# A change to a kernel

A Trainium2 kernel in Tile for eight cores. Each change is traced through the code before it is run; then its result is given, and at the end why.

## The inputs

From the reference program:

~~~python
kernel_name = 'mk_perceiver_d1_seqx_r4_db39cf'
~~~

The reference program's inputs, by name, type and shape, before any split over the cores:

~~~text
x: bfloat16 [1, 256, 1024]
ctx_4096: bfloat16 [1, 4096, 1024]
L0_xattn_Wq: bfloat16 [1024, 4096]
L0_xattn_Wk: bfloat16 [1024, 512]
L0_xattn_Wv: bfloat16 [1024, 512]
L0_xattn_Wo: bfloat16 [4096, 1024]
L0_attn_qkv_w: bfloat16 [12288, 1024]
L0_attn_out_w: bfloat16 [1024, 4096]
L0_attn_gate_w: bfloat16 [4096, 1024]
L0_attn_norm_w: bfloat16 [4096]
L0_ffn_A: bfloat16 [4, 16, 1024]
L0_ffn_B: bfloat16 [4, 1024, 16]
L0_ffn_Wr: bfloat16 [4, 1024]
~~~

## The kernel

This version passes the check below.

~~~python
import math
import numpy as np
import ml_dtypes
import concourse.bass as bass
from concourse import mybir
BF = mybir.dt.bfloat16
F32 = mybir.dt.float32
ACT = mybir.ActivationFunctionType
ALU = mybir.AluOpType
CORES = ("core_a", "core_b", "hbm")
def input_shard_spec():
    return {
        "ctx_4096": (None, CORES, None),
        "L0_xattn_Wq": (None, CORES),
        "L0_xattn_Wo": (CORES, None),
        "L0_attn_qkv_w": (CORES, None),
        "L0_attn_out_w": (None, CORES),
        "L0_attn_gate_w": (CORES, None),
        "L0_attn_norm_w": (CORES,),
    }
def _decay_table():
    H = 32
    base = 1.0 / 2.0 ** (8.0 / H)
    factor = 1.0 - 1 / (32 - 1 + 1e-05) + 1e-05
    slope = base ** (np.arange(H) + 1.0) * factor
    f = np.arange(256)
    diff = f[None, :] - np.arange(128)[:, None]
    d = 0.125 * np.where(diff >= 0, np.exp(-slope[:, None, None] * np.maximum(diff, 0)), 0.0)
    d = d.reshape(8, 4, 128, 2, 128).transpose(0, 2, 3, 1, 4).reshape(8, 128, 1024)
    return np.ascontiguousarray(d).astype(ml_dtypes.bfloat16)
def kernel(tc, ins, outs):
    nc = tc.nc
    x = ins["x"][0]
    ctx = ins["ctx_4096"][0]
    Wq, Wk, Wv, Wo = (ins["L0_xattn_" + n] for n in ("Wq", "Wk", "Wv", "Wo"))
    qkv_w, out_w, gate_w, norm_w = (ins["L0_attn_" + n] for n in ("qkv_w", "out_w", "gate_w", "norm_w"))
    A, B, Wr = (ins["L0_ffn_" + n] for n in ("A", "B", "Wr"))
    out = outs[0][0]
    cbf = np.zeros((128, 256), np.float32)
    cbf[:, :128] = np.eye(128)
    cbf[:, 128:] = 1.0
    cst_bf = nc.inline_tensor(cbf.astype(ml_dtypes.bfloat16), name="cst_bf")
    a = np.arange(128)
    cst_m = nc.inline_tensor(((a[:, None] % 16 == a[None, :] % 16) * 0.125).astype(np.float32), name="cst_m")
    cst_d = nc.inline_tensor(_decay_table(), name="cst_d")
    from contextlib import ExitStack
    with ExitStack() as es:
        E = es.enter_context
        pool = E(tc.sbuf_pool(name="main", bufs=1))
        pp = E(tc.sbuf_pool(name="pt", bufs=8))
        sm = E(tc.sbuf_pool(name="small", bufs=1))
        phase = ExitStack()
        bank = [phase.enter_context(tc.psum_pool(name="pa", bufs=8))]
        def T(name, shape, dt=BF, p=None, tag=None):
            return (p or pool).tile(shape, dt, name=name, tag=tag or name)
        def PT():
            return bank[0].tile([128, 1024], BF, name="t", tag="t")
        def PF():
            return bank[0].tile([128, 512], F32, name="t", tag="t")
        E(tc.manual_schedule(engines={mybir.EngineType.PE, mybir.EngineType.Activation, mybir.EngineType.DVE, mybir.EngineType.Pool}))
        pid = nc.gpsimd.partition_id()
        cb = T("cb", [128, 256])
        xs = T("xs", [128, 2, 1024], tag="xs")
        cx = T("cx", [128, 4, 1024])
        wk = T("wk", [128, 8, 512])
        wv = T("wv", [128, 8, 512])
        wkg = T("wkg", [128, 8, 128])
        wvg = T("wvg", [128, 8, 128])
        wq = T("wq", [128, 8, 512])
        wo = T("wo", [128, 4, 1024])
        X = [None if j in (0, 1, 3, 4) else T("X%d" % j, [128, 64, 32]) for j in range(8)]
        ow = T("ow", [128, 8, 512])
        nw = T("nw", [128, 4])
        dt_ = T("dt", [128, 2, 4, 128])
        mm = T("mm", [128, 128], F32)
        aw = T("aw", [72, 1024])
        bnat = T("bnat", [128, 8, 64])
        xown = [T("xown%d" % t, [128, 128]) for t in range(2)]
        cr = ctx.rearrange("(p k) c -> p k c", k=4)
        wkr = Wk.rearrange("(k p) n -> p k n", p=128)
        wvr = Wv.rearrange("(k p) n -> p k n", p=128)
        nc.sync.dma_start(out=cx[:, 0, :], in_=cr[:, 0, :])
        nc.scalar.dma_start(out=cb[:], in_=cst_bf[:, :])
        nc.sync.dma_start(out=cx[:, 1, :], in_=cr[:, 1, :])
        nc.scalar.dma_start(out=cx[:, 2, :], in_=cr[:, 2, :])
        nc.sync.dma_start(out=cx[:, 3, :], in_=cr[:, 3, :])
        for i in range(4):
            (nc.scalar, nc.sync)[i % 2].dma_start(out=wk[:, 2 * i : 2 * i + 2, :], in_=wkr[:, 2 * i : 2 * i + 2, :])
        nc.sync.dma_start(out=xs[:], in_=x.rearrange("(t p) c -> p t c", t=2))
        for i in range(2):
            nc.sync.dma_start(out=wv[:, 4 * i : 4 * i + 4, :], in_=wvr[:, 4 * i : 4 * i + 4, :])
        nc.sync.dma_start(out=wq[:], in_=Wq.rearrange("(k p) n -> p k n", p=128))
        warm = sm.tile([128, 1], F32, name="warm")
        nc.vector.memset(warm[:], 0.0)
        wz = T("wz", [128, 512], tag="oS")
        nc.vector.memset(wz[:], 0.0)
        f = PF()
        for _ in range(6):
            nc.tensor.matmul(f[:], lhsT=wz[:, 0:128], rhs=wz[:], start=True, stop=True)
        nc.scalar.activation(out=warm[:], in_=warm[:], func=ACT.Exp)
        g = pid // 2
        gs = nc.gpsimd.snap(g * 128)
        nc.gpsimd.tensor_copy(out=wkg[:], in_=wk[:, :, bass.ds(gs, 128)])
        JS = (2, 0, 1, 3, 4, 5, 6, 7)
        SYNC = mybir.DependencyInfo(mybir.DependencyClass.Sync, mybir.DependencyReason.DATA)
        def late(o, i, after, eng=nc.sync):
            d = eng.dma_start(out=o, in_=i)
            tc.add_manual_dep(d.ins, after.ins.name, SYNC, reason="bulk loads behind the exchanges of K and V")
        def load_x(j, after):
            for J in range(4):
                c = 128 * j + 32 * J
                late(X[j][32 * J : 32 * J + 32, 0:48, :], qkv_w[:, c : c + 32].rearrange("(B a) e -> a B e", a=32), after)
        def loads_after_k(after):
            late(wo[:], Wo.rearrange("(h p) n -> p h n", p=128), after)
            load_x(2, after)
        def loads_after_v(after):
            pid_sp = nc.sync.partition_id()
            late(aw[0:64, :], A.rearrange("e r c -> (e r) c"), after)
            late(aw[64:68, :], Wr[:, :], after)
            late(aw[68:72, :], Wr[:, :], after)
            for j in JS[1:]:
                load_x(j, after)
            for t in range(2):
                late(xown[t][:], x[bass.ds(pid_sp * 16 + 128 * t, 16), :].rearrange("p (j n) -> j p n", j=8), after)
            late(mm[:], cst_m[:, :], after)
            for j in JS:
                for J in range(4):
                    c = 128 * j + 32 * J
                    late(X[j][32 * J : 32 * J + 32, 48:64, :], gate_w[:, c : c + 32].rearrange("(B a) e -> a B e", a=32), after)
            with nc.allow_non_contiguous_dma(reason="512 gains"):
                late(nw[:], norm_w.rearrange("(h p) -> p h", p=128), after)
            late(dt_[:].rearrange("p k h f -> p (k h f)"), cst_d[bass.ds(pid_sp, 1), :, :].rearrange("o p f -> p (o f)"), after)
            owr = out_w.rearrange("(k p) n -> p k n", p=128)
            for k in range(4):
                late(ow[:, 2 * k : 2 * k + 2, :], owr[:, 2 * k : 2 * k + 2, :], after)
            for e in range(4):
                late(bnat[:, :, e * 16 : e * 16 + 16], B[e].rearrange("(k p) r -> p k r", p=128), after)
            for h in range(4):
                for J in range(4):
                    c = 128 * h + 32 * J
                    late(Xo[32 * J : 32 * J + 32, h], out_w[:, c : c + 32].rearrange("(B a) e -> a B e", a=32), after)
        ident = cb[:, 0:128]
        ones = cb[:, 128:256]
        mhalf = T("mhalf", [128, 1], F32, sm)
        nc.gpsimd.memset(mhalf[:], -0.5)
        kb = T("kb", [128, 8, 512])
        vb = T("vb", [128, 8, 4, 128])
        kr = T("kr", [128, 8, 512])
        vr = T("vr", [128, 8, 512])
        pair = lambda name, shape, dt=BF, tag=None: [T("%s%d" % (name, t), shape, dt, tag=tag and "%s%d" % (tag, t)) for t in range(2)]
        y1 = pair("y1_", [128, 8, 128], tag="y")
        y1r = pair("y1r", [128, 8, 128])
        ho = pair("ho", [128, 8, 16])
        hT = pair("hT", [128, 8, 8, 16])
        y2 = pair("y2_", [128, 8, 128], tag="y")
        y2r = pair("y2r", [128, 8, 128])
        ss = pair("ss", [128, 8], F32)
        ssr = pair("ssr", [128, 8], F32)
        ex = pair("ex", [128, 72], F32)
        exr = pair("exr", [16, 8, 72], F32)
        fo = pair("fo", [128, 128])
        far = [T("far%d" % k, [128, 8 if k == 0 else 4, 128]) for k in range(3)]
        cc = E(
            tc.collective(
                replica_groups=[list(range(8))],
                shared_outs=[kr[:], vr[:]] + [b[t][:] for b in (y1r, hT, y2r, ssr, exr) for t in range(2)] + [f[:] for f in far],
                sems=15,
            )
        )
        def xchg(k, dst, src, **kw):
            inc = cc.remote_dma_broadcast_einops(dst, src, remote_sem=cc.sems[k], **kw)
            cc.wait_inc(cc.sems[k], inc, acquire=[dst])
        def ln_stats(src, n):
            st = sm.tile([128, 2, 6], F32, name="st%d" % n)
            mv = sm.tile([128, 2], F32, name="mv%d" % n)
            rs = sm.tile([128, 1], F32, name="rs%d" % n)
            for h in range(2):
                nc.vector.bn_stats(out=st[:, h, :], in_=src[:, h * 512 : h * 512 + 512])
            nc.vector.bn_aggr(out=mv[:], in_=st[:].rearrange("p a b -> p (a b)"))
            nc.vector.tensor_scalar(out=rs[:], in0=mv[:, 1:2], scalar1=1e-5, scalar2=None, op0=ALU.add)
            nc.gpsimd.tensor_tensor(out=rs[:], in0=rs[:], in1=mhalf[:], op=ALU.pow)
            return mv, rs
        def ln_apply(src, dst, mv, rs):
            nc.vector.tensor_scalar(out=dst, in0=src, scalar1=mv[:, 0:1], scalar2=rs[:], op0=ALU.subtract, op1=ALU.mult)
        xn = T("xn", [128, 2, 1024], tag="xn")
        xT = T("xT", [128, 8, 2, 128], tag="xT")
        cT = T("cT", [128, 8, 4, 128], tag="cT")
        for k in range(4):
            tp = PT()
            for j in range(8):
                nc.tensor.transpose(tp[:, j * 128 : j * 128 + 128], cx[:, k, j * 128 : j * 128 + 128], ident)
            (nc.scalar.copy if k % 2 else nc.vector.tensor_copy)(out=cT[:, :, k, :], in_=tp[:].rearrange("p (j n) -> p j n", j=8))
        ln = [ln_stats(xs[:, t, :], t) for t in range(2)]
        nc.gpsimd.tensor_copy(out=wvg[:], in_=wv[:, :, bass.ds(gs, 128)])
        ks = [PF() for _ in range(4)]
        def k_mm(gi, j):
            nc.tensor.matmul(ks[gi][:], lhsT=wk[:, j, gi * 128 : gi * 128 + 128], rhs=cT[:, j].rearrange("p k n -> p (k n)"), start=j == 0, stop=j == 7)
        for j in range(4):
            for gi in range(4):
                k_mm(gi, j)
        for gi in range(4):
            for j in range(4, 8):
                k_mm(gi, j)
            nc.vector.tensor_copy(out=kb[:, 2 * gi, :], in_=ks[gi][:])
            nc.scalar.copy(out=kb[:, 2 * gi + 1, :], in_=ks[gi][:])
        xchg(0, kr[:], kb[:], rearrange="R p S f -> S p R f")
        loads_after_k(cc.last_trigger)
        for t in range(2):
            ln_apply(xs[:, t, :], xn[:, t, :], *ln[t])
        vb2 = vb[:].rearrange("p (g u) k d -> p g u k d", u=2)
        def v_rows(k):
            f = PF()
            for j in range(8):
                nc.tensor.matmul(f[:], lhsT=cT[:, j, k, :], rhs=wv[:, j, :], start=j == 0, stop=j == 7)
            fv = f[:].rearrange("p (g d) -> p g d", g=4)
            nc.vector.tensor_copy(out=vb2[:, :, 0, k, :], in_=fv)
            nc.scalar.copy(out=vb2[:, :, 1, k, :], in_=fv)
        for k in range(3):
            v_rows(k)
        for t in range(2):
            tp = PT()
            for j in range(8):
                nc.tensor.transpose(tp[:, j * 128 : j * 128 + 128], xn[:, t, j * 128 : j * 128 + 128], ident)
            (nc.scalar.copy if t % 2 else nc.vector.tensor_copy)(out=xT[:, :, t, :], in_=tp[:].rearrange("p (j n) -> p j n", j=8))
        v_rows(3)
        xchg(1, vr[:], vb[:].rearrange("p s k d -> p s (k d)"), rearrange="R p S f -> S p R f")
        Xo = T("Xo", [128, 4, 32, 32], tag="kb")
        X01 = T("X01", [128, 2, 64, 32], tag="vb")
        X[0:2] = [X01[:, j] for j in range(2)]
        X34 = T("X34", [128, 2, 64, 32], tag="wq")
        X[3:5] = [X34[:, j] for j in range(2)]
        v_sent = cc.last_trigger
        loads_after_v(v_sent)
        qT = T("qT", [128, 2, 4, 128])
        for u in range(2):
            f = PF()
            for h in range(2):
                for j in range(8):
                    nc.tensor.matmul(f[:, h * 256 : h * 256 + 256], lhsT=wq[:, j, (2 * u + h) * 128 : (2 * u + h) * 128 + 128], rhs=xT[:, j].rearrange("p t n -> p (t n)"), start=j == 0, stop=j == 7)
            (nc.scalar.copy, nc.vector.tensor_copy)[u](out=qT[:, :, 2 * u : 2 * u + 2, :].rearrange("p t h n -> p h t n"), in_=f[:].rearrange("p (h t n) -> p h t n", h=2, t=2))
        kl = T("kl", [128, 256])
        vl = T("vl", [128, 256])
        f = PF()
        for j in range(8):
            nc.tensor.matmul(f[:, 0:256], lhsT=wkg[:, j, :], rhs=xT[:, j].rearrange("p t n -> p (t n)"), start=j == 0, stop=j == 7)
        nc.vector.tensor_copy(out=kl[:], in_=f[:, 0:256])
        f = PF()
        for t in range(2):
            for j in range(8):
                nc.tensor.matmul(f[:, t * 128 : t * 128 + 128], lhsT=xT[:, j, t, :], rhs=wvg[:, j, :], start=j == 0, stop=j == 7)
        nc.vector.tensor_copy(out=vl[:], in_=f[:, 0:256])
        ktiles = [(kl, kl[:, t * 128 : t * 128 + 128], vl[:, t * 128 : t * 128 + 128]) for t in range(2)]
        for k in range(4):
            for r in range(8):
                ktiles.append((kr, kr[:, r, k * 128 : k * 128 + 128], vr[:, r, k * 128 : k * 128 + 128]))
        NK = len(ktiles)
        scale = 1.0 / math.sqrt(128.0)
        phase.close()
        phase = ExitStack()
        po = E(tc.psum_pool(name="po", bufs=1, side="right", reuse_waits="tile"))
        bank[0] = E(tc.psum_pool(name="pm", bufs=1, side="right", reuse_waits="tile"))
        ps = phase.enter_context(tc.psum_pool(name="ps", bufs=3, reuse_waits="tile"))
        o = [PF(), po.tile([128, 512], F32, name="o1")]
        pts = []
        acc = pair("acc", [128, 3, 1024])
        NP = NK // 2
        GROUPS = ((nc.vector, (0, 3, 4, 6, 7)), (nc.vector, (9, 10, 12, 13, 15)), (nc.gpsimd, (1, 2, 5, 8, 11, 14)))
        def scores(n):
            t, i = divmod(n, NP)
            s = ps.tile([128, 1024], F32, name="s", tag="s")
            for u in range(2):
                nc.tensor.matmul(s[:, u * 512 : u * 512 + 512], lhsT=ktiles[2 * i + u][1], rhs=qT[:, t].rearrange("p h n -> p (h n)"), start=True, stop=True)
            p = pp.tile([128, 1024], BF, name="p", tag="p")
            nc.scalar.activation(out=p[:], in_=s[:], func=ACT.Exp, scale=scale)
            pts.append(p)
        def sums(n):
            t, i = divmod(n, NP)
            for k, (eng, members) in enumerate(GROUPS):
                if i in members[1:]:
                    first = i == members[1]
                    eng.tensor_add(out=acc[t][:, k, :], in0=pts[t * NP + members[0]][:] if first else acc[t][:, k, :], in1=pts[n][:])
        def av(n):
            t, i = divmod(n, NP)
            for u in range(2):
                nc.tensor.matmul(o[t][:], lhsT=ktiles[2 * i + u][2], rhs=pts[n][:, u * 512 : u * 512 + 512], start=i == 0 and u == 0, stop=i == NP - 1 and u == 1)
        wT = [T("wT%d" % k, [128, 2, 2048], tag=g) for k, g in enumerate(("cx", "cT", "wk", "wv"))]
        def w_cols(j, n0, n1):
            return wT[j // 2][:, j % 2, n0:n1]
        TRANSPOSES = [(j, k) for j in JS for k in range(3)] + [(j, 3) for j in JS] + [(8 + h, k) for h in range(4) for k in range(2)]
        nblk = 0
        def blocks(n):
            nonlocal nblk
            for j, k in TRANSPOSES[nblk : nblk + n]:
                if j < 8:
                    src, dst = X[j][:, 16 * k : 16 * k + 16, :], w_cols(j, 512 * k, 512 * k + 512)
                else:
                    src, dst = Xo[:, j - 8, 16 * k : 16 * k + 16, :], owT[:, j - 8, 512 * k : 512 * k + 512]
                nc.vector.transpose(dst, src.rearrange("p b e -> p (b e)"))
            nblk += n
        ENG = (mybir.EngineType.PE, mybir.EngineType.Activation, mybir.EngineType.DVE, mybir.EngineType.Pool, mybir.EngineType.SP)
        def in_range(sums, n):
            ok = sm.tile([128, 4], F32, name="ok%d" % n)
            okb = sm.tile([128, 1], BF, name="okb%d" % n)
            nc.vector.tensor_scalar(out=ok[:], in0=sums, scalar1=1e-18, scalar2=None, op0=ALU.is_ge)
            nc.vector.scalar_tensor_tensor(out=ok[:], in0=sums, scalar=1e18, in1=ok[:], op0=ALU.is_le, op1=ALU.mult)
            nc.vector.tensor_reduce(out=okb[:], in_=ok[:], axis=mybir.AxisListType.X, op=ALU.min)
            return okb
        def exact(q, dst):
            mx = pp.tile([128, 1024], BF, name="p", tag="p")[:, 0:512]
            sd = T("sd", [128, 3, 512], F32, tag="acc0")
            mb = T("mb", [128, 512], F32, tag="xs")
            mq8 = sm.tile([128, 4], BF, name="mq8", tag="mq8")
            def each(body):
                for t in range(2):
                    body(kl[:, t * 128 : t * 128 + 128], vl[:, t * 128 : t * 128 + 128])
                with tc.For_i(0, 4096, 128) as i:
                    body(kr[:].rearrange("p r f -> p (r f)")[:, bass.ds(i, 128)], vr[:].rearrange("p r f -> p (r f)")[:, bass.ds(i, 128)])
            def score(kap):
                f = PF()
                nc.tensor.matmul(f[:], lhsT=kap, rhs=q, start=True, stop=True)
                return f
            def pass_max(kap, vap):
                nc.vector.tensor_max(out=mx, in0=score(kap)[:], in1=mx)
            def pass_sum(kap, vap):
                nc.vector.tensor_sub(out=sd[:, 0, :], in0=score(kap)[:], in1=mb[:])
                p = pp.tile([128, 1024], BF, name="p", tag="p")
                nc.scalar.activation(out=p[:, 0:512], in_=sd[:, 0, :], func=ACT.Exp, scale=scale)
                for n, w in ((1, vap), (2, ones)):
                    f = PF()
                    nc.tensor.matmul(f[:], lhsT=w, rhs=p[:, 0:512], start=True, stop=True)
                    nc.vector.tensor_add(out=sd[:, n, :], in0=f[:], in1=sd[:, n, :])
            nc.vector.memset(mx, -3.0e38)
            each(pass_max)
            tp = PT()
            for c in range(4):
                nc.tensor.transpose(tp[:, c * 128 : c * 128 + 128], mx[:, c * 128 : c * 128 + 128], ident)
            nc.vector.tensor_reduce(out=mq8[:], in_=tp[:, 0:512].rearrange("p (c k) -> p c k", c=4), axis=mybir.AxisListType.X, op=ALU.max)
            f = PF()
            for c in range(4):
                nc.tensor.matmul(f[:, c * 128 : c * 128 + 128], lhsT=mq8[:, c : c + 1].to_broadcast([128, 128]), rhs=ident, start=True, stop=True)
            nc.vector.tensor_copy(out=mb[:], in_=f[:])
            nc.vector.memset(sd[:, 1:3, :], 0.0)
            each(pass_sum)
            nc.vector.reciprocal(out=sd[:, 2, :], in_=sd[:, 2, :])
            nc.vector.tensor_mul(out=dst, in0=sd[:, 1, :], in1=sd[:, 2, :])
        oS = pair("oS", [128, 512])
        oT = pair("oT", [128, 4, 128])
        rl = [sm.tile([128, 4], F32, name="rl%d" % t) for t in range(2)]
        rb = [sm.tile([128, 4], BF, name="rb%d" % t) for t in range(2)]
        def row_sums(t):
            l = PF()
            srcs = [acc[t][:, k, :] for k in range(3)] + [pts[t * NP + NP - 1][:]]
            for n, src in enumerate(srcs):
                for c in range(8):
                    nc.tensor.matmul(l[:, n * 8 + c : n * 8 + c + 1], lhsT=src[:, c * 128 : c * 128 + 128], rhs=ones[:, 0:1], start=True, stop=True)
            nc.vector.tensor_reduce(out=rl[t][:], in_=l[:, 0:32].rearrange("p (n h) -> p h n", h=4), axis=mybir.AxisListType.X, op=ALU.add)
            with nc.allow_low_precision("weights in bf16"):
                nc.vector.reciprocal(out=rb[t][:], in_=rl[t][:])
            okb[t] = in_range(rl[t][:], t)
        def normalise(t):
            R = PF()
            for h in range(4):
                nc.tensor.matmul(R[:, h * 128 : h * 128 + 128], lhsT=rb[t][:, h : h + 1].to_broadcast([128, 128]), rhs=ident, start=True, stop=True)
            nc.vector.tensor_mul(out=oT[t][:].rearrange("p h n -> p (h n)"), in0=R[:], in1=oS[t][:])
        def guard(t):
            fine = nc.values_load(cnt[t][0:1, 0:1], engines=ENG, min_val=0, max_val=128)
            with tc.If(fine != 128):
                exact(qT[:, t].rearrange("p h n -> p (h n)"), oT[t][:].rearrange("p h n -> p (h n)"))
        def project(lhs, w, y, u, cp):
            cps = cp if isinstance(cp, tuple) else (cp,)
            n = 512 // len(cps)
            for k, c in enumerate(cps):
                f = PF()
                a = u * 512 + k * n
                for h in range(4):
                    nc.tensor.matmul(f[:, 0:n], lhsT=lhs[:, h, :], rhs=w[:, h, a : a + n], start=h == 0, stop=h == 3)
                c(out=y[:, a // 128 : (a + n) // 128, :].rearrange("p j n -> p (j n)"), in_=f[:, 0:n])
        def send_rows(k, y, yr):
            xchg(k, yr[:], y[:], rearrange="R (S p) j n -> S (j p) R n")
        epsr = sm.tile([128, 3], F32, name="epsr")
        nc.gpsimd.memset(epsr[:], 0.0)
        nc.gpsimd.memset(epsr[:, 1:2], 1e-5)
        class Stats:
            def __init__(self, n):
                self.st = sm.tile([128, 6], F32, name="bst%d" % n)
                self.mv = sm.tile([128, 3], F32, name="bmv%d" % n)
                self.mo = sm.tile([128, 3], F32, name="bmo%d" % n)
                self.va = sm.tile([128, 1], F32, name="bva%d" % n)
                self.rs = sm.tile([128, 1], F32, name="brs%d" % n)
                self.mean = self.mo[:, 0:1]
            def parts(self, src):
                mv = self.mv
                nc.vector.bn_stats(out=self.st[:], in_=src)
                nc.vector.bn_aggr(out=mv[:, 0:2], in_=self.st[:])
                nc.vector.scalar_tensor_tensor(out=mv[:, 1:2], in0=mv[:, 0:1], scalar=mv[:, 0:1], in1=mv[:, 1:2], op0=ALU.mult, op1=ALU.add)
                nc.vector.tensor_scalar(out=mv[:, 2:3], in0=mv[:, 0:1], scalar1=-1.0, scalar2=None, op0=ALU.mult)
            def join(self):
                f = PF()
                nc.tensor.matmul(f[:, 0:3], lhsT=mm[:], rhs=epsr[:], start=True, stop=False)
                nc.tensor.matmul(f[:, 0:3], lhsT=mm[:], rhs=self.mv[:], start=False, stop=True)
                nc.vector.tensor_copy(out=self.mo[:], in_=f[:, 0:3])
                nc.vector.scalar_tensor_tensor(out=self.va[:], in0=self.mo[:, 0:1], scalar=self.mo[:, 2:3], in1=self.mo[:, 1:2], op0=ALU.mult, op1=ALU.add)
                nc.gpsimd.tensor_tensor(out=self.rs[:], in0=self.va[:], in1=mhalf[:], op=ALU.pow)
        def sum_sources(yr, extra=None):
            f = PF()
            for r in range(8):
                nc.tensor.matmul(f[:, 0:128], lhsT=ident, rhs=yr[:, r, :], start=r == 0, stop=r == 7 and extra is None)
            if extra is not None:
                nc.tensor.matmul(f[:, 0:128], lhsT=ident, rhs=extra, start=False, stop=True)
            return f
        x1 = pair("x1_", [128, 128], F32)
        h1 = pair("h1_", [128, 128])
        st1 = [Stats(1 + t) for t in range(2)]
        def residual1(t):
            f = sum_sources(y1r[t], xown[t][:])
            nc.vector.tensor_copy(out=x1[t][:], in_=f[:, 0:128])
            st1[t].parts(x1[t][:])
        def rows_norm(t):
            nc.vector.tensor_scalar(out=h1[t][:], in0=x1[t][:], scalar1=st1[t].mean, scalar2=st1[t].rs[:], op0=ALU.subtract, op1=ALU.mult)
        def rows_out(t):
            tp = PT()
            nc.tensor.transpose(tp[:, 0:128], h1[t][:], ident)
            nc.vector.tensor_copy(out=ho[t][:].rearrange("c j p -> c (j p)"), in_=tp[:, 0:128])
            xchg(4 + t, hT[t][:].rearrange("c r j p -> c r (j p)"), ho[t][:].rearrange("c j p -> c (j p)"), repeat="R c f -> S c R f")
        awm = sm.tile([72, 1], F32, name="awm")
        okb = [None, None]
        cnt = [sm.tile([1, 1], mybir.dt.int32, name="cnt%d" % t) for t in range(2)]
        def flag(t):
            f = PF()
            nc.tensor.matmul(f[0:1, 0:1], lhsT=okb[t][:], rhs=ones[:, 0:1], start=True, stop=True)
            nc.vector.tensor_copy(out=cnt[t][:], in_=f[0:1, 0:1])
        HOOKS = {
            19: lambda: nc.scalar.copy(out=oS[0][:], in_=o[0][:]),
            21: lambda: row_sums(0),
            22: lambda: normalise(0),
            23: lambda: flag(0),
            25: lambda: (guard(0), project(oT[0], wo, y1[0], 0, nc.vector.tensor_copy)),
            26: lambda: (project(oT[0], wo, y1[0], 1, nc.vector.tensor_copy), send_rows(2, y1[0], y1r[0])),
            29: lambda: residual1(0),
            31: lambda: st1[0].join(),
            33: lambda: rows_norm(0),
        }
        def center_a():
            nc.vector.tensor_reduce(out=awm[:], in_=aw[:], axis=mybir.AxisListType.X, op=ALU.add)
            nc.vector.tensor_scalar(out=awm[:], in0=awm[:], scalar1=1.0 / 1024, scalar2=None, op0=ALU.mult)
            nc.vector.tensor_scalar(out=aw[:], in0=aw[:], scalar1=awm[:], scalar2=None, op0=ALU.subtract)
        HOOKS[12] = center_a
        BLOCKS = {0: 1, 1: 1, 2: 1} | {n: 1 for n in range(6, 19)} | {n: 1 for n in (19, 20, 24, 25, 27, 28, 30, 32)} | {33: 2}
        for n in range(2 * NP):
            if n in HOOKS:
                HOOKS[n]()
            scores(n)
            if n >= 2:
                av(n - 2)
            if n >= 1:
                sums(n - 1)
            blocks(BLOCKS.get(n, 0))
        sums(2 * NP - 1)
        av(2 * NP - 2)
        av(2 * NP - 1)
        phase.close()
        phase = E(ExitStack())
        bank[0] = phase.enter_context(tc.psum_pool(name="pc", bufs=6, reuse_waits="tile"))
        CP = (nc.vector.tensor_copy, nc.scalar.copy)
        hc = T("hc", [128, 2, 8, 128], tag="xn")
        vs = T("vs", [128, 2, 512], tag="wkg")
        gt = pair("gt", [128, 4, 128])
        GT = T("GT", [128, 2, 4, 128], tag="wvg")
        sq = pair("sq", [128, 4, 128], tag="oS")
        qk = T("qk", [128, 2, 4, 2, 128], tag="xT")
        sT = T("sT", [128, 3, 4, 128], tag="acc0")
        nwh = sm.tile([128, 4], F32, name="nwh")
        def proj(t, n0, dst):
            for j in range(8):
                nc.tensor.matmul(dst, lhsT=w_cols(j, n0, n0 + 128), rhs=hT[t][:, :, j, :], start=j == 0, stop=j == 7)
        th = [T("th%d" % i, [128, 512], F32, tag=g) for i, g in enumerate(("wkt", "xs"))]
        turn = [0]
        def silu2(dst, f):
            h = th[turn[0] % 2]
            turn[0] += 1
            nc.scalar.activation(out=h[:], in_=f[:], func=ACT.Tanh, scale=0.5)
            nc.vector.scalar_tensor_tensor(out=dst, in0=h[:], scalar=1.0, in1=f[:], op0=ALU.add, op1=ALU.mult)
        def qk_head(t, h, s):
            for k in range(2):
                c = (h % 2 * 2 + k) * 128
                proj(t, 384 * h + 128 * k, s[:, c : c + 128])
            if h % 2:
                silu2(qk[:, t, h - 1 : h + 1].rearrange("p h k n -> p (h k n)"), s)
        def qk_proj(t, u):
            s = PF()
            for h in (2 * u, 2 * u + 1):
                qk_head(t, h, s)
        def v_proj(t):
            nc.gpsimd.tensor_copy(out=hc[:, t, 4:8, :].rearrange("c j (r i) -> c j r i", r=8), in_=hT[t][:, :, 4:8, :].rearrange("c r j i -> c j r i"))
            nc.vector.tensor_copy(out=hc[:, t, 0:4, :].rearrange("c j (r i) -> c j r i", r=8), in_=hT[t][:, :, 0:4, :].rearrange("c r j i -> c j r i"))
        def v_mm(t):
            f = PF()
            for j in range(8):
                nc.tensor.matmul(f[:], lhsT=hc[:, t, j, :], rhs=w_cols(j, 0, 1536).rearrange("c (h k n) -> c h k n", h=4, k=3)[:, :, 2, :], start=j == 0, stop=j == 7)
            silu2(vs[:, t, :], f)
        gps = [None, None]
        def gates_mm(t, u):
            if u == 0:
                gps[t] = PF()
            for h in (2 * u, 2 * u + 1):
                proj(t, 1536 + 128 * h, gps[t][:, h * 128 : h * 128 + 128])
        def gates(t):
            nc.scalar.activation(out=gt[t][:].rearrange("p h n -> p (h n)"), in_=gps[t][:], func=ACT.Tanh, scale=0.5)
            nc.vector.scalar_tensor_tensor(out=gt[t][:], in0=gt[t][:], scalar=1.0, in1=nwh[:].unsqueeze(2).to_broadcast([128, 4, 128]), op0=ALU.add, op1=ALU.mult)
        def decayed(t, tk):
            f = PF()
            for h in range(4):
                nc.tensor.matmul(f[:, h * 128 : h * 128 + 128], lhsT=qk[:, tk, h, 1, :], rhs=qk[:, t, h, 0, :], start=True, stop=True)
            nc.vector.tensor_mul(out=sT[:, t + tk].rearrange("p h n -> p (h n)"), in0=f[:], in1=dt_[:, t - tk].rearrange("p h n -> p (h n)"))
        def mix(t):
            f = PF()
            for h in range(4):
                for tk in range(t + 1):
                    nc.tensor.matmul(f[:, h * 128 : h * 128 + 128], lhsT=vs[:, tk, h * 128 : h * 128 + 128], rhs=sT[:, t + tk, h, :], start=tk == 0, stop=tk == t)
            nc.vector.tensor_mul(out=GT[:, t].rearrange("p h n -> p (h n)"), in0=f[:], in1=gt[t][:].rearrange("p h n -> p (h n)"))
            nc.scalar.activation(out=sq[t][:].rearrange("p h n -> p (h n)"), in_=f[:], func=ACT.Square)
        def send_ss(t):
            f = PF()
            for h in range(4):
                nc.tensor.matmul(f[:, 0:1], lhsT=sq[t][:, h, :], rhs=ones[:, 0:1], start=h == 0, stop=h == 3)
            nc.vector.tensor_copy(out=ss[t][:], in_=f[:, 0:1].to_broadcast([128, 8]))
            xchg(6 + t, ssr[t][:], ss[t][:], rearrange="R (S p) j -> S (j p) R")
        awT = T("awT", [128, 8, 72])
        w2 = T("w2", [128, 4, 72])
        bT = T("bT", [64, 8, 128])
        def a_transposed():
            tp = PT()
            for j in range(8):
                nc.tensor.transpose(tp[:, j * 72 : j * 72 + 72], aw[:, j * 128 : j * 128 + 128], ident[0:72, 0:72])
            nc.vector.tensor_copy(out=awT[:].rearrange("p j n -> p (j n)"), in_=tp[:, 0 : 8 * 72])
            nc.vector.tensor_scalar(out=awT[:, :, 68:72], in0=awT[:, :, 68:72], scalar1=0.5, scalar2=None, op0=ALU.mult)
        def out_a():
            f = PF()
            for h in range(4):
                for j in range(8):
                    nc.tensor.matmul(f[:, h * 72 : h * 72 + 72], lhsT=ow[:, j, h * 128 : h * 128 + 128], rhs=awT[:, j, :], start=j == 0, stop=j == 7)
            nc.vector.tensor_copy(out=w2[:].rearrange("p h n -> p (h n)"), in_=f[:, 0 : 4 * 72])
        def b_transposed():
            tp = PT()
            for j in range(8):
                nc.tensor.transpose(tp[0:64, j * 128 : j * 128 + 128], bnat[:, j, :], ident)
            nc.scalar.mul(out=bT[:].rearrange("p j n -> p (j n)"), in_=tp[0:64, :], mul=4.0)
        def send_ext(t):
            f = PF()
            for h in range(4):
                nc.tensor.matmul(f[:, 0:72], lhsT=GT[:, t, h, :], rhs=w2[:, h, :], start=h == 0, stop=h == 3)
            nc.vector.tensor_copy(out=ex[t][:], in_=f[:, 0:72])
            xchg(10 + t, exr[t][:], ex[t][:], rearrange="R (S p) n -> S p R n")
        sd1 = [sm.tile([16, 1], F32, name="sd1%d" % t) for t in range(2)]
        xa = pair("xa", [16, 72], F32)
        def own_a(t):
            f = PF()
            for j in range(8):
                nc.tensor.matmul(f[0:16, 0:72], lhsT=ho[t][:, j, :], rhs=awT[:, j, :], start=j == 0, stop=j == 7)
            nc.vector.tensor_mul(out=sd1[t][:], in0=st1[t].va[0:16, :], in1=st1[t].rs[0:16, :])
            nc.vector.tensor_scalar(out=xa[t][:], in0=f[0:16, 0:72], scalar1=sd1[t][:], scalar2=None, op0=ALU.mult)
        rv = [sm.tile([128, 1], F32, name="rv%d" % t) for t in range(2)]
        x2 = pair("x2_", [128, 128], F32)
        st2 = [Stats(3 + t) for t in range(2)]
        z = [sm.tile([16, 76], F32, name="z%d" % t) for t in range(2)]
        ya = [sm.tile([16, 72], F32, name="ya%d" % t) for t in range(2)]
        top = [sm.tile([16, 8], F32, name="top%d" % t) for t in range(2)]
        gd = [sm.tile([16, 4], F32, name="gd%d" % t) for t in range(2)]
        mk = [sm.tile([16, 4], F32, name="mk%d" % t) for t in range(2)]
        mq = [sm.tile([16, 64], F32, name="mq%d" % t) for t in range(2)]
        ge = [sm.tile([16, 4], F32, name="ge%d" % t) for t in range(2)]
        gm = [sm.tile([16, 64], BF, name="gm%d" % t) for t in range(2)]
        Z = [sm.tile([64, 240], BF, name="Z%d" % t) for t in range(2)]
        for t in range(2):
            nc.gpsimd.memset(z[t][:, 72:76], -3.0e38)
            nc.gpsimd.memset(Z[t][:], 0.0)
        def inv_rms(t):
            nc.vector.tensor_reduce(out=rv[t][:], in_=ssr[t][:], axis=mybir.AxisListType.X, op=ALU.add)
            nc.vector.tensor_scalar(out=rv[t][:], in0=rv[t][:], scalar1=1.0 / 4096, scalar2=1e-5, op0=ALU.mult, op1=ALU.add)
            nc.gpsimd.tensor_tensor(out=rv[t][:], in0=rv[t][:], in1=mhalf[:], op=ALU.pow)
        def residual2(t):
            f = sum_sources(y2r[t])
            nc.vector.scalar_tensor_tensor(out=x2[t][:], in0=f[:, 0:128], scalar=rv[t][:], in1=x1[t][:], op0=ALU.mult, op1=ALU.add)
            st2[t].parts(x2[t][:])
        def ext_sum(t):
            nc.vector.tensor_reduce(out=ya[t][:], in_=exr[t][:].rearrange("p r n -> p n r"), axis=mybir.AxisListType.X, op=ALU.add)
        def logits(t):
            nc.vector.scalar_tensor_tensor(out=z[t][:, 0:72], in0=ya[t][:], scalar=rv[t][0:16, :], in1=xa[t][:], op0=ALU.mult, op1=ALU.add)
            nc.vector.max(out=top[t][:], in_=z[t][:, 68:76])
            nc.vector.tensor_scalar(out=gd[t][:], in0=z[t][:, 64:68], scalar1=top[t][:, 0:1], scalar2=top[t][:, 1:2], op0=ALU.subtract, op1=ALU.subtract)
            nc.vector.tensor_scalar(out=mk[t][:], in0=z[t][:, 68:72], scalar1=top[t][:, 1:2], scalar2=0.5, op0=ALU.is_ge, op1=ALU.mult)
            nc.vector.tensor_mul(out=mq[t][:].rearrange("p (e r) -> p e r", e=4), in0=z[t][:, 0:64].rearrange("p (e r) -> p e r", e=4), in1=mk[t][:].unsqueeze(2).to_broadcast([16, 4, 16]))
        def experts_gate(t):
            rs2 = st2[t].rs
            nc.scalar.activation(out=gd[t][:], in_=gd[t][:], func=ACT.Tanh, scale=rs2[0:16, :])
            nc.vector.tensor_scalar(out=ge[t][:], in0=gd[t][:], scalar1=1.0, scalar2=rs2[0:16, :], op0=ALU.add, op1=ALU.mult)
            nc.vector.tensor_mul(out=gm[t][:].rearrange("p (e r) -> p e r", e=4), in0=mq[t][:].rearrange("p (e r) -> p e r", e=4), in1=ge[t][:].unsqueeze(2).to_broadcast([16, 4, 16]))
        def experts_place(t):
            tp = PT()
            nc.tensor.transpose(tp[0:64, 0:16], gm[t][:], ident[0:16, 0:16])
            nc.vector.tensor_copy(out=Z[t][:, 112:128], in_=tp[0:64, 0:16])
        def rows_final(t):
            f = PF()
            for j in range(8):
                nc.tensor.matmul(f[:, 0:128], lhsT=Z[t][:, (7 - j) * 16 : (7 - j) * 16 + 128], rhs=bT[:, j, :], start=j == 0, stop=j == 7)
            nc.vector.tensor_add(out=fo[t][:], in0=f[:, 0:128], in1=x2[t][:])
            if t == 0:
                xchg(12, far[0][:], fo[t][:], repeat="R (j p) n -> S (R p) j n", sizes={"p": 16})
                nc.sync.dma_start(out=out[0:128, :], in_=far[0][:].rearrange("p j n -> p (j n)"))
                return
            for u in range(2):
                xchg(13 + u, far[1 + u][:], fo[t][64 * u : 64 * u + 64], repeat="R (j p) n -> S (R p) j n", sizes={"p": 16})
            for u in range(2):
                nc.sync.dma_start(out=out[128:256, 512 * u : 512 * u + 512], in_=far[1 + u][:].rearrange("p j n -> p (j n)"))
        owT = T("owT", [128, 4, 1024], tag="vb")
        nc.scalar.copy(out=oS[1][:], in_=o[1][:])
        rows_out(0)
        row_sums(1)
        a_transposed()
        normalise(1)
        flag(1)
        guard(1)
        project(oT[1], wo, y1[1], 0, CP[0])
        project(oT[1], wo, y1[1], 1, CP)
        send_rows(3, y1[1], y1r[1])
        nc.vector.tensor_scalar(out=nwh[:], in0=nw[:], scalar1=0.5, scalar2=None, op0=ALU.mult)
        v_proj(0)
        qk_proj(0, 0)
        blocks(30 - nblk)
        v_mm(0)
        blocks(2)
        residual1(1)
        qk_proj(0, 1)
        blocks(2)
        st1[1].join()
        gates_mm(0, 0)
        decayed(0, 0)
        rows_norm(1)
        gates_mm(0, 1)
        rows_out(1)
        gates(0)
        blocks(2)
        out_a()
        mix(0)
        blocks(4)
        own_a(0)
        project(GT[:, 0], owT, y2[0], 0, CP[0])
        send_ss(0)
        send_ext(0)
        project(GT[:, 0], owT, y2[0], 1, CP[1])
        send_rows(8, y2[0], y2r[0])
        v_proj(1)
        qk_proj(1, 0)
        inv_rms(0)
        qk_proj(1, 1)
        ext_sum(0)
        logits(0)
        v_mm(1)
        residual2(0)
        decayed(1, 0)
        decayed(1, 1)
        st2[0].join()
        gates_mm(1, 0)
        experts_gate(0)
        gates_mm(1, 1)
        gates(1)
        own_a(1)
        mix(1)
        b_transposed()
        experts_place(0)
        send_ext(1)
        project(GT[:, 1], owT, y2[1], 0, CP[1])
        send_ss(1)
        project(GT[:, 1], owT, y2[1], 1, CP)
        send_rows(9, y2[1], y2r[1])
        rows_final(0)
        inv_rms(1)
        ext_sum(1)
        residual2(1)
        st2[1].join()
        logits(1)
        experts_gate(1)
        experts_place(1)
        rows_final(1)
~~~

## The check

Each version is built for the chip and then run in the instruction-level simulator with its race detector on. The run must end, and the outputs must be finite and agree with the reference within bounds. A version can fail by a data race, a semaphore race, a deadlock, NaN or inf, wrong values, a read of memory that it has not written, or a refusal by the build. The simulator fills memory that was never written with NaN and refuses most reads of bytes that still belong to an earlier tile. Tile gives a tile its slot at its first write; tiles of one tag take their slots in the order in which the code first writes them, while other ready work may be reordered; a deadlock over slots is found when the kernel is built.

## Change 1, to the kernel above

~~~diff
--- before.py
+++ after.py
@@ -135,10 +135,6 @@
                 late(ow[:, 2 * k : 2 * k + 2, :], owr[:, 2 * k : 2 * k + 2, :], after)
             for e in range(4):
                 late(bnat[:, :, e * 16 : e * 16 + 16], B[e].rearrange("(k p) r -> p k r", p=128), after)
-            for h in range(4):
-                for J in range(4):
-                    c = 128 * h + 32 * J
-                    late(Xo[32 * J : 32 * J + 32, h], out_w[:, c : c + 32].rearrange("(B a) e -> a B e", a=32), after)
         ident = cb[:, 0:128]
         ones = cb[:, 128:256]
         mhalf = T("mhalf", [128, 1], F32, sm)
@@ -224,7 +220,6 @@
             (nc.scalar.copy if t % 2 else nc.vector.tensor_copy)(out=xT[:, :, t, :], in_=tp[:].rearrange("p (j n) -> p j n", j=8))
         v_rows(3)
         xchg(1, vr[:], vb[:].rearrange("p s k d -> p s (k d)"), rearrange="R p S f -> S p R f")
-        Xo = T("Xo", [128, 4, 32, 32], tag="kb")
         X01 = T("X01", [128, 2, 64, 32], tag="vb")
         X[0:2] = [X01[:, j] for j in range(2)]
         X34 = T("X34", [128, 2, 64, 32], tag="wq")
@@ -286,17 +281,18 @@
         wT = [T("wT%d" % k, [128, 2, 2048], tag=g) for k, g in enumerate(("cx", "cT", "wk", "wv"))]
         def w_cols(j, n0, n1):
             return wT[j // 2][:, j % 2, n0:n1]
-        TRANSPOSES = [(j, k) for j in JS for k in range(3)] + [(j, 3) for j in JS] + [(8 + h, k) for h in range(4) for k in range(2)]
+        TRANSPOSES = [(j, k) for j in JS for k in range(3)] + [(j, 3) for j in JS]
         nblk = 0
         def blocks(n):
             nonlocal nblk
             for j, k in TRANSPOSES[nblk : nblk + n]:
-                if j < 8:
-                    src, dst = X[j][:, 16 * k : 16 * k + 16, :], w_cols(j, 512 * k, 512 * k + 512)
-                else:
-                    src, dst = Xo[:, j - 8, 16 * k : 16 * k + 16, :], owT[:, j - 8, 512 * k : 512 * k + 512]
-                nc.vector.transpose(dst, src.rearrange("p b e -> p (b e)"))
+                nc.vector.transpose(w_cols(j, 512 * k, 512 * k + 512), X[j][:, 16 * k : 16 * k + 16, :].rearrange("p b e -> p (b e)"))
             nblk += n
+        def o_block(h, cp):
+            tp = PT()
+            for j in range(8):
+                nc.tensor.transpose(tp[:, j * 128 : j * 128 + 128], ow[:, j, h * 128 : h * 128 + 128], ident)
+            cp(out=owT[:, h, :], in_=tp[:])
         ENG = (mybir.EngineType.PE, mybir.EngineType.Activation, mybir.EngineType.DVE, mybir.EngineType.Pool, mybir.EngineType.SP)
         def in_range(sums, n):
             ok = sm.tile([128, 4], F32, name="ok%d" % n)
@@ -445,16 +441,17 @@
             nc.vector.tensor_scalar(out=awm[:], in0=awm[:], scalar1=1.0 / 1024, scalar2=None, op0=ALU.mult)
             nc.vector.tensor_scalar(out=aw[:], in0=aw[:], scalar1=awm[:], scalar2=None, op0=ALU.subtract)
         HOOKS[12] = center_a
-        BLOCKS = {0: 1, 1: 1, 2: 1} | {n: 1 for n in range(6, 19)} | {n: 1 for n in (19, 20, 24, 25, 27, 28, 30, 32)} | {33: 2}
+        BLOCKS = {0: 1, 1: 1, 2: 1} | {n: 1 for n in range(6, 19)} | {n: 1 for n in (19, 20, 25, 26, 27, 28, 30, 32)} | {33: 2}
         for n in range(2 * NP):
             if n in HOOKS:
                 HOOKS[n]()
             scores(n)
             if n >= 2:
                 av(n - 2)
-            if n >= 1:
-                sums(n - 1)
+            if n >= 2:
+                sums(n - 2)
             blocks(BLOCKS.get(n, 0))
+        sums(2 * NP - 2)
         sums(2 * NP - 1)
         av(2 * NP - 2)
         av(2 * NP - 1)
@@ -616,9 +613,10 @@
         nc.scalar.copy(out=oS[1][:], in_=o[1][:])
         rows_out(0)
         row_sums(1)
-        a_transposed()
+        o_block(0, CP[1])
         normalise(1)
         flag(1)
+        o_block(1, CP[1])
         guard(1)
         project(oT[1], wo, y1[1], 0, CP[0])
         project(oT[1], wo, y1[1], 1, CP)
@@ -626,23 +624,24 @@
         nc.vector.tensor_scalar(out=nwh[:], in0=nw[:], scalar1=0.5, scalar2=None, op0=ALU.mult)
         v_proj(0)
         qk_proj(0, 0)
-        blocks(30 - nblk)
+        blocks(28 - nblk)
         v_mm(0)
-        blocks(2)
+        a_transposed()
         residual1(1)
         qk_proj(0, 1)
         blocks(2)
+        o_block(2, CP[1])
         st1[1].join()
-        gates_mm(0, 0)
+        o_block(3, CP[1])
         decayed(0, 0)
         rows_norm(1)
+        blocks(2)
+        gates_mm(0, 0)
+        rows_out(1)
         gates_mm(0, 1)
-        rows_out(1)
         gates(0)
-        blocks(2)
         out_a()
         mix(0)
-        blocks(4)
         own_a(0)
         project(GT[:, 0], owT, y2[0], 0, CP[0])
         send_ss(0)
@@ -654,25 +653,25 @@
         inv_rms(0)
         qk_proj(1, 1)
         ext_sum(0)
-        logits(0)
         v_mm(1)
         residual2(0)
         decayed(1, 0)
         decayed(1, 1)
+        gates_mm(1, 0)
         st2[0].join()
-        gates_mm(1, 0)
-        experts_gate(0)
+        logits(0)
         gates_mm(1, 1)
         gates(1)
         own_a(1)
+        experts_gate(0)
         mix(1)
         b_transposed()
-        experts_place(0)
         send_ext(1)
         project(GT[:, 1], owT, y2[1], 0, CP[1])
         send_ss(1)
         project(GT[:, 1], owT, y2[1], 1, CP)
         send_rows(9, y2[1], y2r[1])
+        experts_place(0)
         rows_final(0)
         inv_rms(1)
         ext_sum(1)
~~~

### Trace

1. Hunks in order.
   - The `Xo` loads leave `loads_after_v`, and tile `Xo` (tag "kb") goes.
   - `TRANSPOSES` loses its 8 `Xo` entries, leaving 32. `blocks` writes only `w_cols`.
   - A new `o_block(h, cp)` makes 8 PE transposes of `ow` into a PSUM bank, then copies to `owT[:, h, :]` (tag "vb").
   - `BLOCKS` trades 24 for 26. `sums` lags by two, with an extra `sums(2 * NP - 2)` after the loop.
   - In the tail, `o_block(0)` replaces `a_transposed()`, `o_block(1)` precedes `guard(1)`, and `a_transposed` moves after `v_mm(0)`.
   - `blocks(30 - nblk)` becomes `blocks(28 - nblk)`, later `blocks` and `gates_mm` calls shift, and `o_block(2)` and `o_block(3)` are added.
   - `logits(0)`, `experts_gate(0)` and `experts_place(0)` move later, and `gates_mm(1, 0)` moves before `st2[0].join()`.

2. Removal of `Xo`. Remaining uses of the name: the loads, the tile and the `blocks` branch are all deleted. Tag "kb" keeps only `kb`. No reader of `Xo` is left, so no wait dangles.

3. Does `o_block` compute the same `owT`? The load gives `ow[p, k, n] = out_w[128k + p, n]`. Transposing `ow[:, j, h*128:+128]` puts column n of head block h on partitions and row 128j + p at column j*128 + p. That is the layout `project(GT[:, 0], owT, ...)` reads as `w[:, h, a : a + n]`. The operands are bf16 in SBUF, the output is a `PT()` of [128, 1024] BF, 2048 bytes, one bank, and pairs are aligned. ACT reads PSUM and writes SBUF, which is legal. Values are right and all four h are written before the first `project(GT[:, 0], owT, ...)`.

4. `sums` lag. With NK = 34, NP = 17 and 8 `p` slots, `scores(n)` for n = 8 needs the slot of some earlier tile free, such as `pts[0]`. Its last readers are `sums(3)`, now issued in trip 5, and `av(0)`, trip 2. Middle: `scores(25)` follows `guard(0)`, whose `exact` traces `mx` and three `p` tiles; these can take the slots of `pts[17]` to `pts[20]`. `pts[17]` (i = 0) is last read by `sums(20)`, issued in trip 22, and `pts[20]` (i = 3) by the same call. `scores(25)` then needs a free slot, such as that of `pts[21]`, read by `sums(21)` in trip 23. End: trip 33 issues `sums(31)`, then 32 and 33 follow the loop, so nothing is dropped or doubled. `row_sums(0)` at trip 21 reads `acc[0]`, finished by `sums(15)` in trip 17, and `pts[16]`, which keeps its slot until then. This change holds.

5. How many blocks run before the loop ends? Trips 0, 1, 2 give 3; 6..18 give 13; 19, 20, 25, 26, 27, 28, 30, 32 give 8; trip 33 gives 2. The total is 26, as before, so indices 0..25 are issued. Indices 0..23 are `(j, k)` with k < 3; 24.. are `(j, 3)` in the order `JS = (2, 0, 1, 3, 4, 5, 6, 7)`. Thus 24 is (2,3), 25 is (0,3), 26 is (1,3). After the loop `(1,3)` has not been issued.
   The tail calls give 26, 27, then 28, 29, then 30, 31. `gates_mm(0, 0)`, which needs every k = 3 block, comes after the last pair, so `w_cols` is written before it is read.

6. Can `owT` take its slot where `o_block(0, CP[1])` first writes it? Pool `main` has `bufs=1`, so tag "vb" is one slot, holding in turn `vb`, `X01` and `owT`. `X[0:2] = [X01[:, j] for j in range(2)]`, so `X[1]` is part of tile `X01`. Block 26 reads `X[1][:, 48:64, :]`. So `X01` is still to be read when `owT` is first written: `X01` frees only after the DVE transpose (1,3), issued by `blocks(28 - nblk)`, after `qk_proj(0, 0)`.
   In the earlier order the first `owT` write was index 32, after index 26 on the same DVE queue, so it was satisfied there.

7. Could DVE reach block 26 before ACT's copy? `manual_schedule` names PE, Activation, DVE and Pool, so each keeps the written order. On ACT the order is: `oS[1]` copy, the `o_block(0)` copy, the `o_block(1)` copy, then ACT's share of `guard(1)`, the `CP[1]` copy of `project(oT[1], wo, y1[1], 1, CP)`, and the `Tanh` activations of `silu2` from `qk_proj(0, 0)`.
   On DVE, block 26 comes behind the `scalar_tensor_tensor` of those same `silu2` calls, which read `h`, written by that `Tanh`.
   The cycle: the ACT copy into `owT` waits for the release of `X01`; that release waits for DVE block 26; block 26 stands behind DVE `silu2`; that reads ACT's `Tanh`; that `Tanh` stands behind the ACT copy in ACT's queue. The Trainium skill states ScalarE and VectorE queues are strict FIFO, so nothing on the chip breaks the cycle either.

8. Does anything shorten `X01`'s life, such as a per-half release? `X01` is one `T(...)` of [128, 2, 64, 32], and a release waits for all accessors of the tile. Even a partial release would not help: `owT` spans 4 × 1024 bf16 = 8192 bytes, the same as `X01`. Row h = 0 of `owT` covers bytes 0..2047, in `X[0]`'s half, but the slot passes as a whole.
   So the cycle holds on every schedule, independent of data, and does not rely on `guard`'s branch being taken.

9. Remaining moves. `a_transposed` still follows `center_a` (hook 12) and precedes `out_a` and `own_a(0)`. `logits(0)` still follows `ext_sum(0)`, `inv_rms(0)` and `own_a(0)`; `experts_gate(0)` follows `logits(0)` and `st2[0].join()`; `experts_place(0)` precedes `rows_final(0)`. `b_transposed` precedes `rows_final(0)` as well. No second fault appears there.

10. Weighing. The arithmetic of `o_block` and the lag in `sums` are sound. The one fault is the slot of tag "vb": `owT` is first written with block (1,3) of `X01` still ahead on DVE, and DVE gets there only through ACT work queued behind that write. It is certain, and a deadlock over slots is found at build time, before any simulated read could go wrong. The forecast is a deadlock.

Verdict before the run: it deadlocks (chance of passing: 3 in 100).

### Result

The version deadlocked.

~~~text
concourse.bass_interp.DeadlockException: Deadlock detected!
Tile owT_1102 (needed by I-1158, InstTensorCopy from kernel.py::295) is waiting for a slot of tag 'vb' of pool 'main' (bufs=1); all of that tag's slots are held by X01_370.
If the tiles on a line above must be live at the same time, raise bufs= for their tag or give some of them another tag.
Core 0, ins I-1177, InstTensorCopy from kernel.py::295 deadlocked waiting for instruction I-1158, InstTensorCopy from kernel.py::295 to start in instruction I-1177
Core 0, ins I-1180, InstTensorLoad from kernel.py::362 deadlocked waiting for instruction I-1177, InstTensorCopy from kernel.py::295 to start in instruction I-1180
Core 0, ins I-1192, BassTileConditionalBlock from kernel.py::363 deadlocked waiting for instruction I-1180, InstTensorLoad from kernel.py::362 to start in instruction I-1192
Core 0, ins I-1280, InstMatmult from kernel.py::372 deadlocked waiting for instruction I-1278, InstTensorTensor from kernel.py::341 to complete in instruction I-1280
Core 0, ins I-1280, InstMatmult from kernel.py::372 deadlocked waiting for instruction I-1192, BassTileConditionalBlock from kernel.py::363 to start in instruction I-1280
Core 0, ins I-1280, InstMatmult from kernel.py::372 deadlocked waiting for instruction I-1275, InstMatmult from kernel.py::326 to start in instruction I-1280
Core 0, ins I-1280, InstMatmult from kernel.py::372 deadlocked waiting for instruction I-1252, InstMatmult from kernel.py::326 to start in instruction I-1280
Core 0, ins I-1281, InstMatmult from kernel.py::372 deadlocked waiting for instruction I-1278, InstTensorTensor from kernel.py::341 to complete in instruction I-1281
Core 0, ins I-1281, InstMatmult from kernel.py::372 deadlocked waiting 
~~~

## Trying a fix

Steps 6 and 7 found this: `owT_1102`, needed by ACT copy I-1158 of `o_block(0, CP[1])`, waits for tag 'vb', held by `X01_370` until block 26. A repair can use a slot already free there; "kb", emptied by the removal of `Xo`, has the same 8192 bytes.

~~~diff
--- before.py
+++ after.py
@@ -610,5 +610,5 @@
             for u in range(2):
                 nc.sync.dma_start(out=out[128:256, 512 * u : 512 * u + 512], in_=far[1 + u][:].rearrange("p j n -> p (j n)"))
-        owT = T("owT", [128, 4, 1024], tag="vb")
+        owT = T("owT", [128, 4, 1024], tag="kb")
         nc.scalar.copy(out=oS[1][:], in_=o[1][:])
         rows_out(0)
~~~

Only `kb` precedes `owT` in tag "kb", and its last use is the K send of `xchg(0, ...)`, which waits for nothing in the tail. The ACT copy can then start and block 26 keeps its place. Both tiles take 8192 bytes per partition, so the space total stays. The remaining risk is a hidden second fault in the moved tail calls or the lagged `sums`; the recount of PSUM and `p` slots shows none. Chance of passing: 88 in 100.

The patched version passed the check.

The run confirms that `owT` gets a slot and that no second fault of the change stops the check; the patched version was not run on a chip. The patch cures the fault: the copy waits for `kb`, not for `X01`. It gives up no part of the change. Issuing block 26 before `o_block(0, CP[1])` would be another place to mend, which no run tested.

## Why change 1 failed

A tile takes its slot at its first write, and the slot is free only when the earlier tile's accesses are done; the check's rules give the first half, and the message's "held by X01_370" shows the second. In the kernel before the change `owT` was also tagged "vb", but its first write was index 32, behind index 26 on the same DVE queue, so the last read of `X01` always came first.

On a chip. The build stops while the instructions are being ordered, so no program exists and nothing reaches a chip.

The trace in hindsight. The cause was reached, and step 6 decided it: `X01` owes block (1,3) when `owT` is first written. Step 7 closes the cycle through the `Tanh`; the message prints its first links through `guard(1)`'s load and conditional block, which step 7 lists on ACT but not on DVE, and the printed part is cut off before any line for block 26. Both paths stand in the code.

One slip, step 7: "those same `silu2` calls". `qk_proj(0, 0)` makes one, at h = 1. The other counts hold: 26 blocks, 32 transposes left, the four `p` tiles of `exact`, 8192 bytes.

Step 8 leaned on whole-tile release, the builder's behaviour; "held by X01_370" bears it out. Its aside "Even a partial release would not help" is wrong for a release by bytes: `o_block(0)` and `o_block(1)` write bytes 0..4095, all in `X[0]`'s half, whose last read is block 25 in the loop, and `o_block(2)` comes after block 26. The slot passes whole, so the verdict does not change. Step 10's build-time claim is settled too. No second fault was named, and none showed: the patched version keeps the lagged `sums` and the moved tail calls.

To carry over. When a change moves a tile's first write to an earlier place or another engine, list what the previous tile of its tag still has to be read for, and check that no such read waits for that write through any chain of queues and dependencies, a conditional block over several engines included.
